# A change to a kernel

A Trainium2 kernel in raw Bass. Each change is traced through the code before it is run; then its result is given, and at the end why.

## The inputs

From the reference program:

~~~python
kernel_name = 'mk_macaron_d1_jaxref_r4_942f94'
_drawn_inputs = setup_inputs
def setup_inputs(seed: int=0):
    np.random.seed(seed)
    _w = jnp.asarray
    def _L0_attn_setup():
        import jax, jax.numpy as jnp
        import numpy as np
        D = 256
        M = 16
        H = D // M
        EPS = 1e-05
        def _rmsnorm(x, w, eps=EPS):
            var = jnp.mean(jnp.square(x), axis=-1, keepdims=True)
            return x * jax.lax.rsqrt(var + eps) * w
        key = jax.random.key(seed)
        ks = jax.random.split(key, 5)
        B, T = (4, 256)
        x = jax.random.normal(ks[0], (B, T, D), dtype=jnp.float32)
        norm_w = jnp.ones((D,), dtype=jnp.float32)
        s = 1.0 / np.sqrt(D)
        W_v = jax.random.uniform(ks[1], (D, D), dtype=jnp.float32, minval=-s, maxval=s)
        W_a = jax.random.uniform(ks[2], (H * M * (M + 1), D), dtype=jnp.float32, minval=-s, maxval=s)
        W_out = jax.random.uniform(ks[3], (D, D), dtype=jnp.float32, minval=-s, maxval=s)
        return {'x': x, 'norm_w': norm_w, 'W_v': W_v, 'W_a': W_a, 'W_out': W_out}
    _L0_attn_in = _L0_attn_setup()
    def _L0_ffn_setup():
        import jax, jax.numpy as jnp
        import numpy as np
        D, H, E, K, S = (256, 512, 8, 2, 1)
        B, L = (4, 512)
        key = jax.random.key(seed)
        ks = jax.random.split(key, 9)
        std = 0.02
        return {'x': jax.random.normal(ks[0], (B, L, D), dtype=jnp.float32), 'router_w': jax.random.normal(ks[1], (E, D), dtype=jnp.float32) * std, 'experts_bias': jnp.zeros((E,), dtype=jnp.float32), 'w1': jax.random.normal(ks[2], (E, D, H), dtype=jnp.float32) * std, 'w3': jax.random.normal(ks[3], (E, D, H), dtype=jnp.float32) * std, 'w2': jax.random.normal(ks[4], (E, H, D), dtype=jnp.float32) * std, 'sw1': jax.random.normal(ks[5], (S, D, H), dtype=jnp.float32) * std, 'sw3': jax.random.normal(ks[6], (S, D, H), dtype=jnp.float32) * std, 'sw2': jax.random.normal(ks[7], (S, H, D), dtype=jnp.float32) * std}
    _L0_ffn_in = _L0_ffn_setup()
    _d = {'L0_attn_x': _L0_attn_in['x'], 'L0_attn_norm_w': _L0_attn_in['norm_w'], 'L0_attn_W_v': _L0_attn_in['W_v'], 'L0_attn_W_a': _L0_attn_in['W_a'], 'L0_attn_W_out': _L0_attn_in['W_out'], 'L0_ffn_router_w': _L0_ffn_in['router_w'], 'L0_ffn_experts_bias': _L0_ffn_in['experts_bias'], 'L0_ffn_w1': _L0_ffn_in['w1'], 'L0_ffn_w3': _L0_ffn_in['w3'], 'L0_ffn_w2': _L0_ffn_in['w2'], 'L0_ffn_sw1': _L0_ffn_in['sw1'], 'L0_ffn_sw3': _L0_ffn_in['sw3'], 'L0_ffn_sw2': _L0_ffn_in['sw2']}
    _x0 = _d['L0_attn_x']
    _d['L0_attn_x'] = jax.random.normal(jax.random.fold_in(jax.random.key(seed), 1), (8, 512, 256), dtype=_x0.dtype)
    del _x0
    return _d
def setup_inputs(seed=0):
    import zlib
    import numpy as np
    out = dict(_drawn_inputs(seed))
    spreads = {'L0_attn_norm_w': (1.0, 0.6), 'L0_ffn_experts_bias': (0.0, 0.8)}
    factors = {'L0_attn_W_v': 3.719,
     'L0_attn_W_a': 7.025,
     'L0_attn_W_out': 3.529,
     'L0_ffn_router_w': 5.204,
     'L0_ffn_w1': 4.477,
     'L0_ffn_w3': 4.433,
     'L0_ffn_w2': 4.428,
     'L0_ffn_sw1': 3.185,
     'L0_ffn_sw3': 3.133,
     'L0_ffn_sw2': 3.151}
    for name, (base, spread) in spreads.items():
        noise = np.random.default_rng([zlib.crc32(name.encode()), seed]).standard_normal(out[name].shape)
        drawn = base * np.exp(spread * noise) if base else spread * noise
        out[name] = jnp.asarray(drawn.astype(out[name].dtype))
    for name, factor in factors.items():
        out[name] = (out[name] * factor).astype(out[name].dtype)
    return out
~~~

## The kernel

This version passes the check below. Parts that the changes do not touch are left out, as marked.

~~~python
from contextlib import ExitStack
import concourse.bass as bass
from concourse import mybir
F32 = mybir.dt.float32
F16 = mybir.dt.float16
I32 = mybir.dt.int32
U32 = mybir.dt.uint32
ALU = mybir.AluOpType
ACT = mybir.ActivationFunctionType
AX = mybir.AxisListType
P = 128
BATCH, TIME, D = 8, 512, 256
STEPS = P // BATCH
TILES = TIME // STEPS
KD = D // P
HID = 512
HC = HID // P
NE = 8
ITEM = 256
SHARED = BATCH * TIME // ITEM
SPARSE = 2 * BATCH * TIME // ITEM + NE - 1
HEADS, M = 16, 16
GATE = M * (M + 1)
ROW = GATE + M
WS = 64.0
AS = 4.0
EPS = 1e-5
WEXP = 2 * (2 * KD * HID + HC * D)
O1H, O1L = 0, KD * HID
# ... lines 30 to 37 stand in the diff
def split_weights_high(act, g, base, raw, parts):
    for n, o_hi in enumerate(parts):
        last = act.activation(g.wf[:, base + o_hi:base + o_hi + PART], raw[:, n * PART:(n + 1) * PART], ACT.Copy, scale=WS)
    return last
def split_weights_low(dve, g, base, raw, parts):
    for n, o_hi in enumerate(parts):
        w = base + o_hi
        last = dve.scalar_tensor_tensor(out=g.wf[:, w + PART:w + 2 * PART], in0=raw[:, n * PART:(n + 1) * PART],
                                        scalar=WS, in1=g.wf[:, w:w + PART], op0=ALU.mult, op1=ALU.subtract)
    return last
# ... lines 48 to 56 left out
def load_inputs(nc, g, a):
    with ExitStack() as ctx:
        sem = lambda n: ctx.enter_context(nc.semaphore(n))
        x_in, small_in, iotas, tri, ident_z, consts, shared_in, shared_hi = map(sem, (
# ... lines 61 to 63 left out
        def _(sp):
# ... lines 65 to 72 left out
            sp.wait_ge(x_in, 16 * BATCH)
        @block.gpsimd
        def _(pool):
# ... lines 76 to 78 left out
                                   a["router_w"][:, k * P:(k + 1) * P].rearrange("e p -> p e")).then_inc(small_in, 16)
                pool.dma_start(g.nw, a["norm_w"].rearrange("(k p) -> p k", p=P)).then_inc(small_in, 16)
            pool.dma_start(g.bias, a["bias"].partition_broadcast(P)).then_inc(small_in, 16)
# ... lines 82 to 98 stand in the diff
            act.activation(g.rw[:, 0], g.rw_raw, ACT.Copy, scale=WS).then_inc(consts, 1)
            act.wait_ge(shared_in, 48)
            split_weights_high(act, g, NE * WEXP, staged(g, NE), ALL_PARTS).then_inc(shared_hi, 1)
        @block.vector
        def _(dve):
# ... lines 104 to 113 stand in the diff
def tile_statistics(g, dve, t, stat):
    dve.bn_stats(g.stats[:, bass.ds(t * 6, 6)], g.x2[:, bass.ds(t * D, D)]).then_inc(stat, 1)
def mean_and_variance(g, dve, stat):
    dve.wait_ge(stat, TILES)
    for t in range(TILES):
        last = dve.bn_aggr(g.mv3[:, t], g.stats[:, t * 6:(t + 1) * 6])
    last.then_inc(stat, 1)
    dve.wait_ge(stat, TILES + 1)
def refined_rsqrt(dve, out, root, value, eps, tmp, then):
    then(dve.reciprocal(out, root))
    then(dve.tensor_tensor(tmp, out, out, ALU.mult))
    then(dve.scalar_tensor_tensor(out=tmp, in0=value, scalar=eps, in1=tmp, op0=ALU.add, op1=ALU.mult))
    then(dve.tensor_scalar(tmp, tmp, -0.5, 1.5, ALU.mult, ALU.add))
# ... lines 127 to 132 stand in the diff
        w = g.work
        rows = [w[:, r * 512:(r + 1) * 512] for r in range(2)]
        xt = [w[:, 1024 + r * 512:1536 + r * 512].bitcast(F16).rearrange("p (l k t) -> p l k t", l=2, k=KD) for r in range(2)]
        hid = [w[:, 2048 + r * 512:2560 + r * 512] for r in range(2)]
        hb = [w[:, 4096 + r * 512:4608 + r * 512].bitcast(F16).rearrange("p (l c t) -> p l c t", l=2, c=2) for r in range(4)]
        yst = [g.late[:, 8192 + r * 512:8704 + r * 512] for r in range(2)]
        gat = [g.late[:, r * D:(r + 1) * D] for r in range(GATHERS)]
        spare = [[w, 0, 1024], [g.late, 8192, 9472], [w, 3072, 4096]]
        def temp(n):
            for s in spare:
                if s[1] + n <= s[2]:
                    s[1] += n
                    return s[0][:, s[1] - n:s[1]]
            raise ValueError("no room")
        logit, best, oh0, oh1 = temp(256), temp(256), temp(256), temp(256)
        besti = temp(256).bitcast(U32)
        chosen = temp(64)
        member = temp(128).bitcast(F16)
        cum, slot_of, prod = temp(256), temp(256), temp(256)
# ... lines 152 to 158 stand in the diff
        gp, up_, yp = (g.psum[:, 0:2], g.psum[:, 2:4], g.psum[:, 4:6])
        tp, rp = g.psum[:, 6], g.psum[:, 7]
        tbank = [b.bitcast(F16).rearrange("p (l k t) -> p l k t", l=2, k=KD) for b in (tp, g.psum[:, 4])]
        router_ps = rp[:, 0:256]
# ... lines 163 to 177 stand in the diff
            stored = sem("stored")
# ... lines 179 to 198 stand in the diff
            def transposes(src, bank, done):
                for l in range(2):
                    for k in range(KD):
                        for s in range(2):
                            last = pe.transpose(bank[:, l, k, s * P:(s + 1) * P], src((s * 2 + l) * D + k * P), g.ident16)
                last.then_inc(done, 1)
            def token_rows(n):
                return lambda c: g.xn16[:, bass.ds(n * 4 * D + c, P)]
            def router_rows(n, par):
                pe.wait_ge(r_lo, n + 1)
# ... lines 209 to 211 left out
            def router(n, par):
                pe.wait_ge(r_xt, n + 1)
                for s in range(2):
                    col = n * 2 * NE + s * NE
                    i = 0
                    for k in range(KD):
                        for lx, lw in ((0, 0), (0, 1), (1, 0)):
                            last = pe.matmul(router_ps[:, bass.ds(col, NE)], xt[par][:, lx, k, s * P:(s + 1) * P],
                                             g.rw[:, lw, k], start=(i == 0), stop=(i == 5))
                            i += 1
                last.then_inc(r_mm, 1)
# ... lines 223 to 229 left out
            router(SHARED - 2, 0)
            router(SHARED - 1, 1)
            def ranks():
# ... lines 233 to 244 stand in the diff
                m = 2 * gi + h
                if h == 0:
                    pe.wait_ge(xt_ok, gi + 1)
                if not (isinstance(gi, int) and gi == 0):
                    pe.wait_ge(hid_ok, m - 1)
                for ps, o_hi, o_lo in ((gp, O1H, O1L), (up_, O3H, O3L)):
                    for c in range(2):
                        i = 0
                        for k in range(KD):
                            for lx, o in ((0, o_hi), (0, o_lo), (1, o_hi)):
                                off = o + k * HID + (2 * h + c) * P
                                last = pe.matmul(ps[:, h, c * ITEM:(c + 1) * ITEM], g.wf[:, bass.ds(wbase + off, P)],
# ... lines 257 to 259 left out
            def down(gi, par, h, wbase):
                m = 2 * gi + h
                pe.wait_ge(h_lo, m + 1)
                i = 0
                for c in range(2):
                    for lh, o in ((0, O2H), (0, O2L), (1, O2H)):
                        for s in range(2):
                            off = o + (2 * h + c) * D
                            last = pe.matmul(yp[:, par, s * D:(s + 1) * D],
                                             hb[2 * par + h][:, lh, c, s * P:(s + 1) * P],
                                             g.wf[:, bass.ds(wbase + off, D)],
                                             start=(h == 0 and i == 0), stop=(h == 1 and c == 1 and lh == 1),
                                             skip_group_check=True)
                            i += 1
                last.then_inc(dn_done, 1)
            def item(gi, par, wu, wd, rows_next, y_free):
                up(gi, par, 0, wu)
                rows_next()
                if wd is not None:
                    y_free()
                    down(gi - 1, 1 - par, 0, wd)
                up(gi, par, 1, wu)
                if wd is not None:
                    down(gi - 1, 1 - par, 1, wd)
            ws = NE * WEXP
            nothing = lambda: None
            shared_rows(0, 0)
            item(0, 0, ws, None, lambda: shared_rows(1, 1), nothing)
# ... lines 288 to 299 stand in the diff
            def expert(par):
                return pe.snap(reg[par], min_val=0, max_val=NE - 1) * WEXP
            pe.wait_ge(slots_ok, 1)
            if first:
                pe.wait_ge(split_lo, len(in_turn))
            else:
                pe.wait_ge(w_back, 16)
# ... lines 307 to 313 stand in the diff
                    load_expert(n + 1, 1 - par)
                item(gi, par, cur, before, ahead, lambda: pe.wait_ge(y_sh, gi - 2))
# ... lines 316 to 332 stand in the diff
                load_expert(n + 1, 0)
# ... lines 334 to 347 stand in the diff
            act.activation(g.std, g.mv3[:, :, 1], ACT.Sqrt, bias=g.eps, scale=1.0).then_inc(std, 1)
            def router(n, par):
                act.wait_ge(r_t, n + 1)
                if not (isinstance(n, int) and n < 2):
                    act.wait_ge(r_mm, n - 1)
                act.activation(xt[par].rearrange("p l k t -> p (l k t)"), tbank[par].rearrange("p l k t -> p (l k t)"),
                               ACT.Copy).then_inc(r_xt, 1)
            def row_high(n, par):
                act.wait_ge(r_rows, n + 1)
                act.activation(xn_part(n, 0), hid[par].rearrange("p (s d) -> p s d", s=2), ACT.Copy).then_inc(r_hi, 1)
# ... lines 358 to 363 left out
            with act.Fori(1, SHARED // 2 - 1) as q:
                router(2 * q, 0)
                row_high(2 * q + 2, 0)
                router(2 * q + 1, 1)
# ... lines 368 to 376 stand in the diff
                    act.wait_ge(g.raw_in[u[1]], 48)
# ... lines 378 to 384 stand in the diff
            def x_high(gi, par, last_up):
                act.wait_ge(t_done, gi + 1)
                if last_up is not None:
                    act.wait_ge(up_done, last_up)
                act.activation(xt[par].rearrange("p l k t -> p (l k t)"), tbank[0].rearrange("p l k t -> p (l k t)"),
                               ACT.Copy).then_inc(xt_ok, 1)
            def half(gi, par, h):
                m = 2 * gi + h
                act.wait_ge(up_done, m + 1)
                if not (isinstance(gi, int) and gi == 0):
                    act.wait_ge(h_lo, m - 1)
                act.activation(hid[h], gp[:, h], ACT.Tanh, scale=0.5 / WS).then_inc(tanh_ok, 1)
            def hid_high(gi, par, h):
                m = 2 * gi + h
                act.wait_ge(hid_ok, m + 1)
# ... lines 400 to 402 left out
            def item(gi, par, nxt, y_copy):
                half(gi, par, 0)
                if nxt:
                    x_high(gi + 1, 1 - par, None if isinstance(gi, int) and gi == 0 else 2 * gi)
                hid_high(gi, par, 0)
                half(gi, par, 1)
                hid_high(gi, par, 1)
                y_copy()
            def y_stage(gi, par, n, first):
                act.wait_ge(dn_done, 2 * gi + 2)
                if not first:
                    act.wait_ge(y_out[par], first_free(n))
                act.activation(yst[par], yp[:, par], ACT.Copy).then_inc(y_sp, 1)
            def first_free(nh):
# ... lines 417 to 448 stand in the diff
                with dve.Fori(0, TILES // 8) as q:
                    for n in range(8):
                        tile_statistics(g, dve, 8 * q + n, stat)
                mean_and_variance(g, dve, stat)
            dve.engine_nop().then_inc(var_ok, 1)
            chain = [0]
            def then(ins):
                ins.then_inc(rt, 1)
                chain[0] += 1
                dve.wait_ge(rt, chain[0])
            dve.wait_ge(std, 1)
            refined_rsqrt(dve, g.rstd, g.std, g.mv3[:, :, 1], EPS, g.ms, then)
            def normalise(n, par):
                for s in range(2):
                    t = 2 * n + s
                    last = dve.tensor_scalar(hid[par][:, s * D:(s + 1) * D], g.x2[:, bass.ds(t * D, D)],
# ... lines 465 to 479 left out
            def best_logits():
# ... lines 481 to 483 left out
                for t in range(TILES):
                    last = dve.max(best3[:, t], logit3[:, t])
                then(last)
            def best_experts():
                for t in range(TILES):
                    last = dve.max_index(besti3[:, t], best3[:, t], logit3[:, t])
# ... lines 490 to 504 left out
            def counts():
# ... lines 506 to 508 left out
                for e in range(NE):
                    last = dve.tensor_tensor_scan(cum3[:, e], tot3[:, e], prod[:, 0:TILES], 0.0, ALU.add, ALU.add)
# ... lines 511 to 518 left out
            def slots():
# ... lines 520 to 528 left out
            def tiles():
                passed3 = passed.rearrange("p (n e) -> p n e", e=NE)
                then(dve.tensor_tensor(passed3, g.iota[:, NE + SHARED:].unsqueeze(2).broadcast_to((P, SPARSE, NE)),
# ... lines 532 to 542 stand in the diff
                dve.scalar_tensor_tensor(out=hid[h], in0=hid[h], scalar=1.0, in1=gp[:, h], op0=ALU.add, op1=ALU.mult).then_inc(s_ok, 1)
                dve.wait_ge(s_ok, m + 1)
                dve.scalar_tensor_tensor(out=hid[h], in0=hid[h], scalar=AS / (2 * WS * WS), in1=up_[:, h],
                                         op0=ALU.mult, op1=ALU.mult).then_inc(hid_ok, 1)
            def hid_low(gi, par, h):
                m = 2 * gi + h
                dve.wait_ge(h_hi, m + 1)
                dve.tensor_tensor(hb[2 * par + h][:, 1].rearrange("p c t -> p (c t)"), hid[h],
                                  hb[2 * par + h][:, 0].rearrange("p c t -> p (c t)"), ALU.subtract).then_inc(h_lo, 1)
            def add_y(gi, n, par):
                dve.wait_ge(dn_done, 2 * gi + 2)
                xs = g.x2[:, bass.ds(n * 2 * D, 2 * D)]
                dve.scalar_tensor_tensor(out=xs, in0=yp[:, par], scalar=0.5 / (WS * AS), in1=xs,
                                         op0=ALU.mult, op1=ALU.add).then_inc(y_sh, 1)
            def item(gi, par, add, extra=(None, None)):
                half(gi, par, 0)
                hid_low(gi, par, 0)
                if extra[0]:
                    extra[0]()
                half(gi, par, 1)
                hid_low(gi, par, 1)
                if add is not None:
                    add_y(gi - 1, add, 1 - par)
                if extra[1]:
                    extra[1]()
            item(0, 0, None, (best_logits, best_experts))
# ... lines 569 to 633 stand in the diff
                for k in range(2):
                    n = 2 * t + k
                    r = n % GATHERS
                    if n >= GATHERS:
                        pool.wait_ge(added, n - GATHERS + 1)
                    pool.indirect_dma_start(gat[r], None, g.outs,
                                            bass.IndirectOffsetOnAxis(ap=g.slot[:, k * TILES + t:k * TILES + t + 1], axis=0)
# ... lines 641 to 648 stand in the diff
                    load_weight(sp, a, KEPT - 1 - n // 3, n % 3, piece[n % 2], piece_in[n % 2])
# ... lines 650 to 681 stand in the diff
                                     g.x[b * STEPS:(b + 1) * STEPS, r * per_round:(r + 1) * per_round]).then_inc(stored, 16)
                sp.wait_ge(stored, 16 * BATCH * (TILES // per_round))
ORDER = [("maximum", 0), ("maximum", 1), ("low_next", 0), ("maximum", 2), ("maximum", 3), ("finish", 0),
# ... lines 685 to 688 left out
def attention(nc, g, a):
    with ExitStack() as ctx:
        def sem(n):
            return ctx.enter_context(nc.semaphore(f"att_{n}"))
# ... lines 693 to 713 left out
        raw = [over[:, r * 512:(r + 1) * 512] for r in range(4)]
        late = g.late.bitcast(F16)
# ... lines 716 to 728 left out
        raw_in = [sem(f"raw_in{r}") for r in range(4)]
# ... lines 730 to 737 left out
        y_out, y_in = sem("y_out"), sem("y_in")
# ... lines 739 to 977 left out
            def then(ins):
                ins.then_inc(rc, 1)
                chain[0] += 1
                dve.wait_ge(rc, chain[0])
# ... lines 982 to 1085 left out
def build(nc, a, out):
    g = Core()
    with ExitStack() as ctx:
        def sb(name, shape, dt):
            return ctx.enter_context(nc.sbuf_tensor(name, shape, dt))[:]
        g.x2 = sb("x_tokens", [P, TILES * D], F32)
        g.x = g.x2.rearrange("p (n d) -> p n d", d=D)
        g.wf = sb("expert_weights", [P, (NE + 1) * WEXP], F16)
        late_words = 2 * KD * HEADS * GATE // 2 + 2 * KD * D
        g.late = sb("gate_weights", [P, late_words], F32)
        g.xn = g.late[:, 0:TILES * D]
        g.xn16 = g.xn.bitcast(F16)
        g.work_words = 6144
        g.work = sb("work", [P, g.work_words], F32)
# ... lines 1100 to 1102 left out
        g.before = sb("before", [P, P], F16)
        g.rw_raw = sb("router_raw", [P, KD, NE], F32)
        g.rw = sb("router_weights", [P, 2, KD, NE], F16)
        g.nw = sb("norm_weights", [P, KD], F32)
# ... lines 1107 to 1113 stand in the diff
        g.mv3 = g.mv.rearrange("p (t c) -> p t c", c=2)
        g.std, g.rstd, g.rms, g.ms, g.hs, g.xa, g.xb, g.hb = (sb(n, [P, TILES], F32) for n in (
            "std", "rstd", "rms", "ms", "hs", "xa", "xb", "hb"))
        g.cw = sb("expert_shares", [P, 2 * TILES], F32)
        g.slot = sb("slots_of_tokens", [P, 2 * TILES], U32)
# ... lines 1119 to 1131 stand in the diff
        ffn(nc, g, "f1", a, None)
        attention(nc, g, a)
        ffn(nc, g, "f2", None, out)
# ... lines 1135 to 1152 left out
~~~

## The check

Each version is built for the chip and then run in the instruction-level simulator with its race detector on. The run must end, and the outputs must be finite and agree with the reference within bounds. A version can fail by a data race, a semaphore race, a deadlock, NaN or inf, wrong values, a read of memory that it has not written, or a refusal by the build. The simulator fills memory that was never written with NaN and refuses most reads of bytes that still belong to an earlier tile. The race detector takes semaphore waits and drains, with what follows from them, as order. Queue order serves between TensorE's matmuls and transposes, except in the row-tile case below; on another engine it does not order a compute instruction's write after an earlier compute instruction's read, whatever the distance. It also counts as data races, when nothing orders them, two engines on one PSUM bank and 32-partition quadrant, reads included; two matmuls from different row tiles of one tiling mode into one bank and quadrant; and two Pool instructions in which different Q7 cores both read or both write the same 16 partitions, the cores being counted from each operand's start partition. A wait on an engine's compute instruction covers its earlier compute instructions. Most reads of SBUF or PSUM bytes last written under another tensor's name are refused, padding included.

## Change 1, to the kernel above

~~~diff
--- before.py
+++ after.py
@@ -30,8 +30,11 @@
 O3H, O3L = 2 * KD * HID, 3 * KD * HID
 O2H, O2L = 4 * KD * HID, 4 * KD * HID + HC * D
 KEPT = 2
-EARLY = 12
-GATHERS = 16
+GATHERS = 12
+ROUND = 8
+SLOT_TILES = SPARSE * ITEM // P
+PAIRS = 2 * TILES
+CHUNK = 16
 PART = KD * HID
 class Core:
     pass
@@ -82,17 +85,20 @@
             pool.memset(g.ident, 0.0).then_inc(ident_z, 1)
             pool.memset(g.ones, 1.0).then_inc(ident_z, 1)
             pool.memset(g.before, 1.0).then_inc(ident_z, 1)
-            pool.memset(g.zeros, 0.0).then_inc(tri, 1)
             pool.memset(g.eps, EPS).then_inc(tri, 1)
             pool.iota(g.iota_i[:, 0:NE], pattern=[[1, NE]], base=0, channel_multiplier=0).then_inc(iotas, 1)
             pool.iota(g.iota_i[:, NE:NE + SHARED], pattern=[[ITEM, SHARED]], base=0, channel_multiplier=0).then_inc(iotas, 1)
-            pool.iota(g.iota_i[:, NE + SHARED:], pattern=[[1, SPARSE]], base=0, channel_multiplier=0).then_inc(iotas, 1)
+            c = NE + SHARED + SPARSE
+            pool.iota(g.iota_i[:, NE + SHARED:c], pattern=[[1, SPARSE]], base=0, channel_multiplier=0).then_inc(iotas, 1)
+            pool.iota(g.iota_i[:, c:c + TILES], pattern=[[P, TILES]], base=-BATCH * TIME // 2,
+                      channel_multiplier=1).then_inc(iotas, 1)
+            pool.iota(g.iota_i[:, c + TILES:c + TILES + P], pattern=[[1, P]], base=0, channel_multiplier=0).then_inc(iotas, 1)
             pool.wait_ge(ident_z, 3)
             pool.affine_select(out=g.ident, in_=g.ident, compare_op=ALU.not_equal, fill=1.0, base=0,
                                pattern=[[-1, P]], channel_multiplier=1).then_inc(tri, 1)
             pool.affine_select(out=g.before, in_=g.before, compare_op=ALU.is_gt, fill=0.0, base=0,
                                pattern=[[1, P]], channel_multiplier=-1).then_inc(tri, 1)
-            pool.wait_ge(tri, 4)
+            pool.wait_ge(tri, 3)
         @block.scalar
         def _(act):
             act.wait_ge(small_in, 16 * (KD + 2))
@@ -104,10 +110,13 @@
             dve.wait_ge(consts, 1)
             dve.scalar_tensor_tensor(out=g.rw[:, 1], in0=g.rw_raw, scalar=WS, in1=g.rw[:, 0],
                                      op0=ALU.mult, op1=ALU.subtract)
-            dve.wait_ge(iotas, 3)
-            dve.tensor_copy(g.iota, g.iota_i)
+            dve.wait_ge(iotas, 5)
+            c = NE + SHARED + SPARSE
+            dve.tensor_copy(g.iota, g.iota_i[:, 0:c])
+            dve.tensor_copy(g.token, g.iota_i[:, c:c + TILES])
+            dve.tensor_copy(g.lanes, g.iota_i[:, c + TILES:c + TILES + P])
             dve.tensor_scalar(g.nws, g.nw, WS, None, ALU.mult)
-            dve.wait_ge(tri, 4)
+            dve.wait_ge(tri, 3)
             dve.tensor_copy(g.ident16, g.ident)
             dve.wait_ge(shared_hi, 1)
             split_weights_low(dve, g, NE * WEXP, staged(g, NE), ALL_PARTS)
@@ -127,6 +136,7 @@
     then(dve.tensor_tensor(out, out, tmp, ALU.mult))
 def ffn(nc, g, tag, a, out):
     first, final = a is not None, out is not None
+    early = 12 if first else 8
     with ExitStack() as ctx:
         def sem(n):
             return ctx.enter_context(nc.semaphore(f"{tag}_{n}"))
@@ -152,7 +162,11 @@
         fills = temp(NE * SHARED)
         ntile, tend, count = temp(NE), temp(NE), temp(NE)
         passed = temp(SPARSE * NE)
-        slot_f, ediff = temp(64), temp(32)
+        ediff = temp(32)
+        slot_f, slot_a, slot_b = (g.late[:, 9472 + n * PAIRS:9472 + (n + 1) * PAIRS] for n in range(3))
+        lane_hot = [v.bitcast(F16).rearrange("p (c l) -> p c l", l=P) for v in (w[:, 0:1024], w[:, 3072:4096])]
+        tile_hot = [g.late[:, 8192 + r * 640:8192 + r * 640 + CHUNK * SLOT_TILES // 2].bitcast(F16).rearrange(
+            "p (c a) -> p c a", a=SLOT_TILES) for r in range(2)]
         logit3, best3, besti3 = (v.rearrange("p (t e) -> p t e", e=NE) for v in (logit, best, besti))
         chosen3 = chosen.rearrange("p (k t) -> p k t", k=2)
         cum3 = cum.rearrange("p (e t) -> p e t", e=NE)
@@ -163,15 +177,14 @@
         def xn_part(n, l):
             return g.xn16[:, bass.ds(n * 4 * D, 4 * D)].rearrange("p (s l d) -> p s l d", s=2, l=2)[:, :, l]
         (stat, var_ok, std, r_rows, r_t, r_xt, r_hi, r_lo, r_mm, rt, diff_ok, e_ok, member_ok, rank_ok, slots_ok,
-         scattered, t_done, xt_ok, up_done, tanh_ok, s_ok, hid_ok, h_hi, h_lo, dn_done, y_sh, y_sp,
+         lanes_ok, tiles_ok, inv_ok, tok_ok, xn_saved, t_done, xt_ok, up_done, tanh_ok, s_ok, hid_ok, h_hi, h_lo, dn_done, y_sh, y_sp,
          added) = map(sem, (
              "stat", "var_ok", "std", "r_rows", "r_t", "r_xt", "r_hi", "r_lo", "r_mm", "rt", "diff_ok", "e_ok",
-             "member_ok", "rank_ok", "slots_ok", "scattered", "t_done", "xt_ok", "up_done",
+             "member_ok", "rank_ok", "slots_ok", "lanes_ok", "tiles_ok", "inv_ok", "tok_ok", "xn_saved", "t_done", "xt_ok", "up_done",
              "tanh_ok", "s_ok", "hid_ok", "h_hi", "h_lo", "dn_done", "y_sh", "y_sp", "added"))
         if first:
-            zeroed, w_saved, split_hi, split_lo, new_stat = map(sem, (
-                "zeroed", "w_saved", "split_hi", "split_lo", "new_stat"))
-            piece_in = [sem("piece_in0"), sem("piece_in1")]
+            w_saved, split_hi, split_lo, new_stat = map(sem, ("w_saved", "split_hi", "split_lo", "new_stat"))
+            piece_in = [g.raw_in[NE - 1], g.raw_in[NE - 2]]
         else:
             w_back = sem("w_back")
         if final:
@@ -179,20 +192,27 @@
         rows_sp = [sem("rows_sp0"), sem("rows_sp1")]
         y_out = [sem("y_out0"), sem("y_out1")]
         gat_in = g.gat_in
-        gathers_before = 0 if first else 2 * TILES // GATHERS
+        def gathers_with(r):
+            return len(range(r, PAIRS, GATHERS))
         piece = [w[:, 0:PART], g.late[:, 8192:8192 + PART]]
         n_whole, n_pieces = NE - KEPT, 3 * KEPT
-        units = {item: [] for item in range(EARLY)}
+        units = {item: [] for item in range(early)}
         for n in range(n_whole):
-            units[3 + n].append(("expert", NE - 1 - n))
+            units[(0, 0, 1, 1, 2, 3)[n]].append(("expert", NE - 1 - n))
         for n in range(n_pieces):
-            units[EARLY - 5 + n if n < 2 else EARLY - 4 + n // 2].append(("piece", n))
-        in_turn = [u for item in range(EARLY) for u in units[item]]
+            units[7 + n // 2].append(("piece", n))
+        in_turn = [u for item in range(early) for u in units[item]]
         def unit(u):
             kind, n = u
             if kind == "expert":
                 return in_turn.index(u), n * WEXP, staged(g, n), ALL_PARTS
             return in_turn.index(u), (KEPT - 1 - n // 3) * WEXP, piece[n % 2], ALL_PARTS[n % 3:n % 3 + 1]
+        slot_f_all = g.late[:, 9472:9472 + SLOT_TILES]
+        def tile_one_hot(eng, c, n):
+            j = c * CHUNK + n
+            t = j % TILES
+            return eng.tensor_scalar(tile_hot[c % 2][:, n], g.lanes[:, 0:SLOT_TILES], slot_a[:, j:j + 1],
+                                     g.token[:, t:t + 1], ALU.is_equal, ALU.mult)
         block = ctx.enter_context(nc.Block())
         @block.tensor
         def _(pe):
@@ -233,12 +253,20 @@
                 pe.wait_ge(member_ok, 1)
                 pe.matmul(rp[:, 0:256], g.before, member, start=True, stop=True)
                 pe.matmul(rp[:, 256:512], g.ones, member, start=True, stop=True).then_inc(rank_ok, 1)
+            def tokens_of_slots(c):
+                pe.wait_ge(lanes_ok, c + 1)
+                pe.wait_ge(tiles_ok, c + 1)
+                for n in range(CHUNK):
+                    last = pe.matmul(rp[:, 0:SLOT_TILES], lane_hot[c % 2][:, n], tile_hot[c % 2][:, n],
+                                     start=(c == 0 and n == 0), stop=((c + 1) * CHUNK == PAIRS and n == CHUNK - 1),
+                                     skip_group_check=True)
+                last.then_inc(inv_ok, 1)
             def shared_rows(gi, n):
                 if not (isinstance(gi, int) and gi == 0):
                     pe.wait_ge(xt_ok, gi)
                 transposes(token_rows(n), tbank[0], t_done)
             def sparse_rows(gi, half, par):
-                pe.wait_ge(rows_sp[par], 16 * (half - EARLY // 2) + 16)
+                pe.wait_ge(rows_sp[par], 32 * (half - early // 2) + 32)
                 pe.wait_ge(xt_ok, gi)
                 transposes(lambda c: rows[par].bitcast(F16)[:, c:c + P], tbank[0], t_done)
             def up(gi, par, h, wbase):
@@ -288,12 +316,18 @@
             item(1, 1, ws, ws, lambda: shared_rows(2, 2), nothing)
             ranks()
             item(2, 0, ws, ws, lambda: shared_rows(3, 3), nothing)
-            with pe.Fori(0, (EARLY - 4) // 2) as q:
-                m, n = 2 * q + 3, 2 * q + 4
-                item(m, 1, ws, ws, lambda: shared_rows(m + 1, m + 1), lambda: pe.wait_ge(y_sh, m - 2))
-                item(n, 0, ws, ws, lambda: shared_rows(n + 1, n + 1), lambda: pe.wait_ge(y_sh, n - 2))
-            gi = EARLY - 1
-            item(gi, 1, ws, ws, lambda: sparse_rows(EARLY, EARLY // 2, 0), lambda: pe.wait_ge(y_sh, gi - 2))
+            for n in range(3, 7):
+                item(n, n % 2, ws, ws, lambda: shared_rows(n + 1, n + 1), lambda: pe.wait_ge(y_sh, n - 2))
+                if n >= 5:
+                    tokens_of_slots(2 * (n - 5))
+                    tokens_of_slots(2 * (n - 5) + 1)
+            if early > 8:
+                with pe.Fori(0, (early - 8) // 2) as q:
+                    m, n = 2 * q + 7, 2 * q + 8
+                    item(m, 1, ws, ws, lambda: shared_rows(m + 1, m + 1), lambda: pe.wait_ge(y_sh, m - 2))
+                    item(n, 0, ws, ws, lambda: shared_rows(n + 1, n + 1), lambda: pe.wait_ge(y_sh, n - 2))
+            gi = early - 1
+            item(gi, 1, ws, ws, lambda: sparse_rows(early, early // 2, 0), lambda: pe.wait_ge(y_sh, gi - 2))
             reg = [pe.alloc_register(f"{tag}_expert{r}") for r in range(2)]
             def load_expert(n, par):
                 pe.reg_load(reg[par], g.texp[0:1, bass.ds(n, 1)])
@@ -307,7 +341,7 @@
             load_expert(0, 0)
             before = ws
             for n in range(3):
-                gi, par = EARLY + n, n % 2
+                gi, par = early + n, n % 2
                 cur = expert(par)
                 def ahead():
                     sparse_rows(gi + 1, (gi + 1) // 2, 1 - par)
@@ -316,17 +350,17 @@
                 before = cur
             with pe.Fori(0, (SPARSE - 5) // 2) as q:
                 n = 2 * q + 3
-                gi = EARLY + n
+                gi = early + n
                 before, cur = expert(0), expert(1)
                 def ahead_of_even():
-                    sparse_rows(gi + 1, q + EARLY // 2 + 2, 0)
+                    sparse_rows(gi + 1, q + early // 2 + 2, 0)
                     load_expert(n + 1, 0)
                 def ahead_of_odd():
-                    sparse_rows(gi + 2, q + EARLY // 2 + 2, 1)
+                    sparse_rows(gi + 2, q + early // 2 + 2, 1)
                     load_expert(n + 2, 1)
                 item(gi, 1, cur, before, ahead_of_even, lambda: pe.wait_ge(y_sp, n - 2))
                 item(gi + 1, 0, expert(0), cur, ahead_of_odd, lambda: pe.wait_ge(y_sp, n - 1))
-            n, gi = SPARSE - 2, EARLY + SPARSE - 2
+            n, gi = SPARSE - 2, early + SPARSE - 2
             before, cur = expert(0), expert(1)
             def ahead_of_last():
                 sparse_rows(gi + 1, (gi + 1) // 2, 0)
@@ -334,14 +368,18 @@
             item(gi, 1, cur, before, ahead_of_last, lambda: pe.wait_ge(y_sp, n - 2))
             last_e = expert(0)
             g0 = gi + 2
-            item(gi + 1, 0, last_e, cur, lambda: shared_rows(g0, EARLY), lambda: pe.wait_ge(y_sp, n - 1))
-            item(g0, 1, ws, last_e, lambda: shared_rows(g0 + 1, EARLY + 1), lambda: pe.wait_ge(y_sp, n))
-            item(g0 + 1, 0, ws, ws, lambda: shared_rows(g0 + 2, EARLY + 2), lambda: pe.wait_ge(y_sp, n + 1))
-            item(g0 + 2, 1, ws, ws, lambda: shared_rows(g0 + 3, EARLY + 3), lambda: pe.wait_ge(y_sp, n + 2))
-            item(g0 + 3, 0, ws, ws, nothing, lambda: pe.wait_ge(y_sh, EARLY + 1))
-            pe.wait_ge(y_sh, EARLY + 2)
-            down(g0 + 3, 0, 0, ws)
-            down(g0 + 3, 0, 1, ws)
+            item(gi + 1, 0, last_e, cur, lambda: shared_rows(g0, early), lambda: pe.wait_ge(y_sp, n - 1))
+            item(g0, 1, ws, last_e, lambda: shared_rows(g0 + 1, early + 1), lambda: pe.wait_ge(y_sp, n))
+            item(g0 + 1, 0, ws, ws, lambda: shared_rows(g0 + 2, early + 2), lambda: pe.wait_ge(y_sp, n + 1))
+            item(g0 + 2, 1, ws, ws, lambda: shared_rows(g0 + 3, early + 3), lambda: pe.wait_ge(y_sp, n + 2))
+            for m in range(3, SHARED - early - 1):
+                item(g0 + m, 1 - m % 2, ws, ws, lambda: shared_rows(g0 + m + 1, early + m + 1),
+                     lambda: pe.wait_ge(y_sh, early + m - 2))
+            m = SHARED - early - 1
+            item(g0 + m, 0, ws, ws, nothing, lambda: pe.wait_ge(y_sh, early + m - 2))
+            pe.wait_ge(y_sh, early + m - 1)
+            down(g0 + m, 0, 0, ws)
+            down(g0 + m, 0, 1, ws)
         @block.scalar
         def _(act):
             act.wait_ge(var_ok, 1)
@@ -368,9 +406,6 @@
                 row_high(2 * q + 3, 1)
             router(SHARED - 2, 0)
             router(SHARED - 1, 1)
-            if first:
-                act.dma_start(g.slots.rearrange("(n p) d -> p n d", p=P),
-                              g.zeros.unsqueeze(1).broadcast_to((P, SPARSE * ITEM // P, D))).then_inc(zeroed, 16)
             def split(u):
                 n, base, raw, parts = unit(u)
                 if u[0] == "expert":
@@ -378,7 +413,7 @@
                     if u[1] + 2 < NE:
                         act.wait_ge(split_lo, in_turn.index(("expert", u[1] + 2)) + 1)
                 else:
-                    act.wait_ge(piece_in[u[1] % 2], 16 * (u[1] // 2 + 1))
+                    act.wait_ge(piece_in[u[1] % 2], 48 + 16 * (u[1] // 2 + 1))
                     if u[1] % 3 == 0:
                         act.wait_ge(split_lo, in_turn.index(("expert", KEPT - 1 - u[1] // 3 + 2)) + 1)
                 split_weights_high(act, g, base, raw, parts).then_inc(split_hi, 1)
@@ -417,32 +452,33 @@
                 return 16 * nh
             nothing = lambda: None
             x_high(0, 0, None)
-            item(0, 0, True, nothing)
-            item(1, 1, True, nothing)
+            for n in range(2):
+                item(n, n, True, nothing)
+                for u in units[n] if first else []:
+                    split(u)
             act.wait_ge(diff_ok, 1)
             act.activation(ediff, ediff, ACT.Exp).then_inc(e_ok, 1)
             if first:
-                for n in range(2, EARLY):
+                for n in range(2, early):
                     item(n, n % 2, True, nothing)
                     for u in units[n]:
                         split(u)
             else:
-                with act.Fori(1, EARLY // 2) as q:
+                with act.Fori(1, early // 2) as q:
                     item(2 * q, 0, True, nothing)
                     item(2 * q + 1, 1, True, nothing)
-            gi = EARLY
+            gi = early
             item(gi, 0, True, nothing)
             item(gi + 1, 1, True, lambda: y_stage(gi, 0, 0, True))
             item(gi + 2, 0, True, lambda: y_stage(gi + 1, 1, 0, True))
             with act.Fori(0, (SPARSE - 3) // 2) as q:
-                b = EARLY + 2 * q + 3
+                b = early + 2 * q + 3
                 item(b, 1, True, lambda: y_stage(b - 1, 0, q + 1, False))
                 item(b + 1, 0, True, lambda: y_stage(b, 1, q + 1, False))
-            gi = EARLY + SPARSE
+            gi = early + SPARSE
             item(gi, 1, True, lambda: y_stage(gi - 1, 0, SPARSE // 2, False))
-            item(gi + 1, 0, True, nothing)
-            item(gi + 2, 1, True, nothing)
-            item(gi + 3, 0, False, nothing)
+            for m in range(1, SHARED - early):
+                item(gi + m, 1 - m % 2, m < SHARED - early - 1, nothing)
         @block.vector
         def _(dve):
             if first:
@@ -532,11 +568,26 @@
                                        tend.unsqueeze(1).broadcast_to((P, SPARSE, NE)), ALU.is_ge))
                 then(dve.tensor_reduce(prod[:, 0:SPARSE], passed3, AX.X, ALU.add))
                 then(dve.tensor_scalar(g.texp, prod[:, 0:SPARSE], NE - 1.0, None, ALU.min))
+            def places():
+                then(dve.tensor_scalar(slot_a, slot_f, 1.0 / P, 0.5 - 0.5 / P, ALU.mult, ALU.subtract))
+                then(dve.tensor_scalar(slot_a, slot_a, 8388608.0, None, ALU.add))
+                then(dve.tensor_scalar(slot_a, slot_a, 8388608.0, None, ALU.subtract))
+                then(dve.scalar_tensor_tensor(out=slot_b, in0=slot_a, scalar=-float(P), in1=slot_f, op0=ALU.mult, op1=ALU.add))
                 dve.engine_nop().then_inc(slots_ok, 1)
-            def split(u):
-                n, base, raw, parts = unit(u)
-                dve.wait_ge(split_hi, n + 1)
-                split_weights_low(dve, g, base, raw, parts).then_inc(split_lo, 1)
+            def one_hots(c):
+                if c >= 2:
+                    dve.wait_ge(inv_ok, c - 1)
+                for n in range(CHUNK):
+                    j = c * CHUNK + n
+                    last = dve.tensor_scalar(lane_hot[c % 2][:, n], g.lanes, slot_b[:, j:j + 1], None, ALU.is_equal)
+                    if n % 2 == 0:
+                        last = tile_one_hot(dve, c, n)
+                last.then_inc(lanes_ok, 1)
+            def decode():
+                dve.wait_ge(inv_ok, PAIRS // CHUNK)
+                then(dve.tensor_scalar(slot_f_all, rp[:, 0:SLOT_TILES], BATCH * TIME / 2.0, None, ALU.add))
+                then(dve.tensor_copy(g.tok, slot_f_all))
+                dve.engine_nop().then_inc(tok_ok, 1)
             def half(gi, par, h):
                 m = 2 * gi + h
                 dve.wait_ge(tanh_ok, m + 1)
@@ -569,65 +620,75 @@
             item(1, 1, 0, (members, None))
             item(2, 0, 1, (shares, counts))
             item(3, 1, 2, (slots, tiles))
-            if first:
-                for n in range(3, EARLY):
-                    if n > 3:
-                        item(n, n % 2, n - 1)
-                    for u in units[n]:
-                        split(u)
-            else:
-                with dve.Fori(2, EARLY // 2) as q:
+            places()
+            item(4, 0, 3, (lambda: one_hots(0), lambda: one_hots(1)))
+            item(5, 1, 4, (None, lambda: one_hots(2)))
+            item(6, 0, 5, (lambda: one_hots(3), decode))
+            item(7, 1, 6)
+            if early > 8:
+                with dve.Fori(4, early // 2) as q:
                     item(2 * q, 0, 2 * q - 1)
                     item(2 * q + 1, 1, 2 * q)
-            item(EARLY, 0, EARLY - 1)
+            item(early, 0, early - 1)
             with dve.Fori(0, (SPARSE - 1) // 2) as q:
-                b = EARLY + 2 * q + 1
+                b = early + 2 * q + 1
                 item(b, 1, None)
                 item(b + 1, 0, None)
-            def combine(t, r, k, cnt):
-                dve.wait_ge(gat_in[r], cnt)
-                xs = g.x2[:, bass.ds(t * D, D)]
-                if k == 1:
-                    dve.wait_ge(added, 2 * t + 1)
-                dve.scalar_tensor_tensor(out=xs, in0=gat[r], scalar=g.cw[:, bass.ds(t + k * TILES, 1)], in1=xs,
-                                         op0=ALU.mult, op1=ALU.add).then_inc(added, 1)
-            def combine_tiles(t, rounds, n0, n1):
-                for n in range(n0, n1):
-                    for k in range(2):
-                        combine(t + n, 2 * n + k, k, 16 * rounds + 16 * gathers_before + 16)
-                    if first:
-                        dve.wait_ge(added, 2 * (t + n) + 2)
-                        tile_statistics(g, dve, t + n, new_stat)
-            b, per_round = EARLY + SPARSE, GATHERS // 2
+            def combine(t):
+                for k in range(2):
+                    n = 2 * t + k
+                    r = n % GATHERS
+                    earlier = n // GATHERS + (0 if first else gathers_with(r))
+                    dve.wait_ge(gat_in[r], 16 * earlier + 16)
+                    xs = g.x2[:, t * D:(t + 1) * D]
+                    if k == 1:
+                        dve.wait_ge(added, n)
+                    dve.scalar_tensor_tensor(out=xs, in0=gat[r], scalar=g.cw[:, t + k * TILES:t + k * TILES + 1], in1=xs,
+                                             op0=ALU.mult, op1=ALU.add).then_inc(added, 1)
+                if first:
+                    dve.wait_ge(added, 2 * t + 2)
+                    tile_statistics(g, dve, t, new_stat)
+            b, per_item = early + SPARSE, 3 if first else 4
             item(b, 1, None)
-            item(b + 1, 0, EARLY)
-            item(b + 2, 1, EARLY + 1)
-            combine_tiles(0, 0, 0, per_round // 2)
-            item(b + 3, 0, EARLY + 2)
-            combine_tiles(0, 0, per_round // 2, per_round)
-            add_y(b + 3, EARLY + 3, 0)
-            with dve.Fori(1, TILES // per_round) as q:
-                combine_tiles(q * per_round, q, 0, per_round)
+            for m in range(1, SHARED - early):
+                item(b + m, 1 - m % 2, early + m - 1)
+                for t in range(per_item * (m - 1), per_item * m):
+                    combine(t)
+            add_y(b + SHARED - early - 1, SHARED - 1, 0)
+            for t in range(per_item * (SHARED - early - 1), TILES):
+                combine(t)
             if first:
                 mean_and_variance(g, dve, new_stat)
         @block.gpsimd
         def _(pool):
+            def split(u):
+                n, base, raw, parts = unit(u)
+                pool.wait_ge(split_hi, n + 1)
+                split_weights_low(pool, g, base, raw, parts).then_inc(split_lo, 1)
+            before_slots = n_whole
+            if first:
+                for u in in_turn[:before_slots]:
+                    split(u)
             pool.wait_ge(slots_ok, 1)
+            for c in range(PAIRS // CHUNK):
+                if c >= 2:
+                    pool.wait_ge(inv_ok, c - 1)
+                for n in range(1, CHUNK, 2):
+                    last = tile_one_hot(pool, c, n)
+                last.then_inc(tiles_ok, 1)
             if first:
-                pool.wait_ge(zeroed, 16)
-            for t in range(TILES):
-                for k in range(2):
-                    pool.indirect_dma_start(g.slots, bass.IndirectOffsetOnAxis(ap=g.slot[:, k * TILES + t:k * TILES + t + 1], axis=0),
-                                            g.xn[:, t * D:(t + 1) * D], None).then_inc(scattered, 16)
-            def store(n, par):
-                first = pool.snap(n * ITEM)
-                pool.wait_ge(y_sp, n + 1)
-                pool.dma_start(g.outs[bass.ds(first, ITEM)].rearrange("(s p) d -> p s d", p=P),
-                               yst[par].rearrange("p (s d) -> p s d", s=2)).then_inc(y_out[par], 16)
-            with pool.Fori(0, SPARSE // 2) as q:
-                store(2 * q, 0)
-                store(2 * q + 1, 1)
-            store(SPARSE - 1, 0)
+                for u in in_turn[before_slots:]:
+                    split(u)
+                pool.wait_ge(split_lo, len(in_turn))
+            pool.wait_ge(tok_ok, 1)
+            pool.wait_ge(xn_saved, 16)
+            for n in range(SPARSE):
+                if n >= 2:
+                    pool.wait_ge(t_done, early + n - 1)
+                for s in range(2):
+                    c = 2 * n + s
+                    pool.indirect_dma_start(rows[n % 2][:, s * D:(s + 1) * D], None, g.xn_dram,
+                                            bass.IndirectOffsetOnAxis(ap=g.tok[:, c:c + 1], axis=0)).then_inc(rows_sp[n % 2], 16)
             pool.wait_ge(y_out[0], 16 * (SPARSE // 2 + 1))
             pool.wait_ge(y_out[1], 16 * (SPARSE // 2))
             for t in range(TILES):
@@ -641,8 +702,11 @@
                                             ).then_inc(gat_in[r], 16)
         @block.sync
         def _(sp):
+            sp.wait_ge(r_lo, SHARED)
+            sp.dma_start(g.xn_dram.rearrange("(t p) d -> p t d", p=P),
+                         g.xn.rearrange("p (t d) -> p t d", d=D)).then_inc(xn_saved, 16)
             if first:
-                sp.wait_ge(slots_ok, 1)
+                sp.wait_ge(inv_ok, PAIRS // CHUNK)
                 for n in range(n_pieces):
                     if n >= 2:
                         sp.wait_ge(split_lo, in_turn.index(("piece", n - 2)) + 1)
@@ -650,32 +714,29 @@
                 sp.wait_ge(split_lo, len(in_turn))
             else:
                 sp.dma_start(g.wf[:, KEPT * WEXP:NE * WEXP], g.w_dram).then_inc(w_back, 16)
-            sp.wait_ge(scattered, 16 * 2 * TILES)
-            def load(n, par, gi):
+            def store(n, par):
                 start = sp.snap(n * ITEM)
-                if not (isinstance(n, int) and n < 2):
-                    sp.wait_ge(t_done, gi - 1)
-                sp.dma_start(rows[par].rearrange("p (s d) -> p s d", s=2),
-                             g.slots[bass.ds(start, ITEM)].rearrange("(s p) d -> p s d", p=P)).then_inc(rows_sp[par], 16)
-            load(0, 0, EARLY)
-            load(1, 1, EARLY + 1)
+                sp.wait_ge(y_sp, n + 1)
+                sp.dma_start(g.outs[bass.ds(start, ITEM)].rearrange("(s p) d -> p s d", p=P),
+                             yst[par].rearrange("p (s d) -> p s d", s=2)).then_inc(y_out[par], 16)
             loops = (SPARSE - 3) // 2
             with sp.Fori(0, loops) as q:
-                n = 2 * q
-                load(n + 2, 0, EARLY + n + 2)
-                load(n + 3, 1, EARLY + n + 3)
+                store(2 * q, 0)
+                store(2 * q + 1, 1)
                 if first:
                     bit = (NE - KEPT) * WEXP // loops
                     sp.dma_start(g.w_dram[:, bass.ds(q * bit, bit)],
                                  g.wf[:, bass.ds(q * bit + KEPT * WEXP, bit)]).then_inc(w_saved, 16)
-            load(SPARSE - 1, 0, EARLY + SPARSE - 1)
+            store(SPARSE - 3, 0)
+            store(SPARSE - 2, 1)
+            store(SPARSE - 1, 0)
             if first:
                 sp.wait_ge(w_saved, 16 * loops)
             if final:
                 sp.wait_ge(y_sh, SHARED)
-                per_round = GATHERS // 2
+                per_round = ROUND
                 for r in range(TILES // per_round):
-                    sp.wait_ge(added, GATHERS * (r + 1))
+                    sp.wait_ge(added, 2 * per_round * (r + 1))
                     for b in range(BATCH):
                         t0 = r * per_round * STEPS
                         sp.dma_start(out[b, t0:t0 + per_round * STEPS].rearrange("(n t) d -> t n d", t=STEPS),
@@ -1107,7 +1168,10 @@
         g.nws = sb("scaled_norm_weights", [P, KD], F32)
         g.bias = sb("router_bias", [P, NE], F32)
         g.eps = sb("eps", [P, 1], F32)
-        g.iota_i = g.work[:, 1024:1024 + NE + SHARED + SPARSE].bitcast(I32)
+        g.iota_i = g.work[:, 1024:1024 + NE + SHARED + SPARSE + TILES + P].bitcast(I32)
+        g.token = sb("token_numbers", [P, TILES], F32)
+        g.lanes = sb("lanes", [P, P], F16)
+        g.tok = sb("tokens_of_slots", [P, SLOT_TILES], U32)
         g.iota = sb("iota", [P, NE + SHARED + SPARSE], F32)
         g.stats = sb("stats", [P, TILES * 6], F32)
         g.mv = sb("mean_var", [P, TILES * 2], F32)
@@ -1119,13 +1183,12 @@
         g.texp = sb("experts_of_tiles", [P, SPARSE], I32)
         g.psum = ctx.enter_context(nc.psum_tensor("psum", [P, 8, 512], F32))[:]
         rows = SPARSE * ITEM
-        g.slots = nc.dram_tensor("slot_rows", (rows, D), F32, kind="Internal").ap()
+        g.xn_dram = nc.dram_tensor("token_rows", (BATCH * TIME, D), F32, kind="Internal").ap()
         g.outs = nc.dram_tensor("slot_outputs", (rows, D), F32, kind="Internal").ap()
         g.w_dram = nc.dram_tensor("split_weights", (P, (NE - KEPT) * WEXP), F16, kind="Internal").ap()
         gd = [nc.dram_tensor(f"gates{r}", (P, HEADS * ROW), F32, kind="Internal").ap() for r in range(2)]
         g.g_dram = gd
         g.y_dram = nc.dram_tensor("head_outputs", (P, STEPS * M), F32, kind="Internal").ap()
-        g.zeros = g.late[:, late_words - D:late_words]
         g.raw_in = {e: ctx.enter_context(nc.semaphore(f"raw_in{e}")) for e in range(KEPT, NE)}
         g.gat_in = [ctx.enter_context(nc.semaphore(f"gat_in{r}")) for r in range(GATHERS)]
         load_inputs(nc, g, a)
~~~

### Trace

1. Hunks in order.
- Constants: `GATHERS` 12, `SLOT_TILES` = 39*256/128 = 78, `PAIRS` 64, `CHUNK` 16.
- `load_inputs`: two new iotas, a longer `iota_i`, new `g.token` and `g.lanes`, `zeros` gone, `tri` now 3.
- `ffn` head: `early` is 12 or 8; `slot_f/slot_a/slot_b` move to `late[9472:9664]`; `lane_hot` and `tile_hot` are added; semaphores are renamed; `piece_in` reuses `raw_in`; `units` is reordered.
- PE: `tokens_of_slots` into bank 7 (`rp`), counts on `rows_sp` of 32 per pair, a longer tail.
- ACT: splits from item 0, loops over `early`.
- DVE: `places`, `one_hots`, `decode`; splits leave; `combine` is unrolled.
- Pool: weight splits, half of the tile one-hots, row gathers from `xn_dram`.
- SP: saves `xn`, loads pieces, stores `outs`.
- `build`: `token`, `lanes`, `tok`, `xn_dram`.

2. Iotas. Offsets are c = 8+16+39 = 63, then 32, then 128, so 223 words, which is the new `iota_i` width. The increments are three plus two, and DVE waits `iotas` 5. `tri` receives eps and two affine_selects, 3, matching both waits. Token values are -2048+128t+p, from -2048 to 2047, all exact in fp16. Nothing wrong here.

3. Temps. `w[0:1024]` holds logit, best, oh0, oh1. `late` takes besti 8192, chosen 8448, member 8512, cum 8640, slot_of 8896, prod 9152 to 9408, the three 8-word ones to 9432, and ediff to 9464. `fills` and `passed` go to `w[3072:3512]`. `tile_hot[1]` spans 8832 to 9456 and `lane_hot[1]` is `w[3072:4096]`. Are the old contents still wanted when Pool or DVE overwrites them? Pool waits `slots_ok`, raised after `places`, whose every step passes through `then`; shares, slots and tiles came earlier on DVE, and ediff's Exp was awaited for the shares (its lines are partly left out). No live temp is visible.

4. One-hot handshake. DVE writes lanes and even tile columns, Pool odd columns, disjoint. PE waits `lanes_ok` c+1 and `tiles_ok` c+1. Reuse at c=2 waits `inv_ok` 1 and at c=3 waits 2, on both engines. Deadlock? PE runs chunks 0 and 1 after item 5. DVE supplied both in item 4, and from DVE PE's item 5 needs only item 4's `h_lo`, `hid_ok` and `y_sh` 3. DVE's `one_hots(2)` closes item 5, after PE could issue its downs. `one_hots(3)` sits in item 6 before half 1, with `inv_ok` 2 available. `decode` waits 4; PE's item 6 needs `h_lo` 12 from item 5, then lanes 4, already sent. Pool's six expert splits wait only for ACT items 0 to 3, which do not need `slots_ok`. No cycle appears.

5. Bank 7. Does PE write `rp` while DVE reads ranks? `lanes_ok` 1 follows slots and tiles on DVE. `decode` reads only after `inv_ok` 4, and no later PE write to bank 7 is printed in that call. The group uses start only at its first matmul, so it accumulates as the Trainium skill's PSUM page describes.

6. Pieces. `piece_in[0]` is `raw_in[7]`, already at 48 from three loads; ACT waits 64, 80, 96 for pieces 0, 2, 4. Could a piece increment meet ACT's earlier wait for 48? SP waits `inv_ok` 4, which needs Pool's tiles, which follow `split_hi` 6, after those waits. `piece[0]` overlies `lane_hot[0]` and `piece[1]` overlies `tile_hot`, both last read by the matmuls counted in `inv_ok`. Ordered.

7. Rows. SP saves `xn` after `r_lo` 16 as row t*128+p, which agrees with the token number. Gather n waits `t_done` early+n-1, exactly item n-2's transposes. Two DMAs of 16 give PE's 32 per use: for n=2, half-early/2 = 1, wait 64; for n=38, 19*32+32 = 640 = 20 uses. In the first call the gather also waits for all splits. The stores cover 0 to 35 in 18 trips, then 36, 37, 38; `y_out[0]` reaches 20 stores and `y_out[1]` 19.

8. Combine. `gat` ends at word 3072, while the remaining shared tokens start at 8*512 = 4096. In the final call m=7 combines tiles 24 to 27 (items 12, 13), after add 14; add 13 lies behind DVE's own `s_ok` waits of that item. Tiles 28 to 31 follow add 15 and several `added` waits. First call: tiles 0 to 8, then 9 to 31. Second use of slot r waits 16*(earlier+1), with `gathers_with(r)` 6 for r<4, else 5, matching n//12 trips. Sound.

9. Pool operands: `scalar_tensor_tensor` and `tensor_scalar` are on SBUF only. The Trainium skill does not refuse these on GpSimd. Both pointer scalars are F32.

10. Arithmetic in `places`. For slot = 128a+l the first line gives a + l/128 - 0.49609375. Adding 8388608 = 2^23 should round to an integer. Does it for every a? With a≥1 the sum is above 2^23, fp32 spacing is 1, and l=0 gives a-0.496, l=127 gives a+0.496, both rounding to a. With a=0 and small l the sum falls below 2^23, where spacing is 0.5. For l=0 the sum is 8388607.50390625; its neighbours are 8388607.5 and 8388608, and the nearer is 8388607.5. Subtracting leaves `slot_a` = -0.5.

11. Extent. Values below -0.25 round to -0.5: l/128 < 0.24609, so l = 0 to 31. From l=32 the value is -0.246 or more and rounds to 0. For slots 0 to 31, `is_equal` of lanes 0..77 against -0.5 is never true, so the `tile_hot` row is all zeros. `slot_b` is 64+slot, but it multiplies zeros, so no other slot is damaged. Column 0, lanes 0 to 31 of `rp` therefore stay 0, and `decode` gives token 2048.

12. Are slots 0 to 31 used? The `slots` body is left out. `g.before` keeps 1 only where j-p > 0, an exclusive rank, and the constant 0.5-0.5/P fits zero-based slots; `outs` also has rows 0 to 9983. So expert 0's first 32 pairs occupy them. They are gathered as the valid row of token 2048, and `outs[0:32]` hold that token's expert output. The 32 real tokens then gather it with their own `cw`. This is finite and wrong, in both ffn calls, and attention takes the first call's error onward.

13. Weighing: no race, cycle or unwritten read was found. The riskiest accesses otherwise, `piece` and `rows` over the one-hots, are closed by the `inv_ok` and `tok_ok` waits. The rounding fault occurs on every schedule, needing only zero-based slots. The forecast is wrong values; the residual doubt is the hidden slot base and how wide the bounds are.

Verdict before the run: it gives wrong values (chance of passing: 13 in 100).

### Result

The version was refused by the build.

~~~text
ValueError: I-5784: Engine Pool is invalid for TensorScalarPtr instruction. Must be DVE. A scalar_tensor_tensor runs only on the Vector engine (DVE), and the compiler refuses the program. Use nc.vector.scalar_tensor_tensor
  line 662, in ffn: @block.gpsimd
  line 671, in _: split(u)
  line 667, in split: split_weights_low(pool, g, base, raw, parts).then_inc(split_lo, 1)
  line 48, in split_weights_low: last = dve.scalar_tensor_tensor(out=g.wf[:, w + PART:w + 2 * PART], in0=raw[:, n * PART:(n + 1) * PART],
~~~

## Trying a fix

The build refuses line 48, a `scalar_tensor_tensor`, because it comes from Pool: lines 662, 671 and 667 lead from the gpsimd block through `split(u)` to `split_weights_low(pool, ...)`. The change set this off by moving `split` from DVE to Pool; step 9 wrongly allowed it. Returning it would undo the move, so Pool must scale `raw` in place, wait, then subtract the high half; ACT's read precedes `split_hi`, reuse follows `split_lo`. Two printed faults lie behind it. Steps 10 to 12 found the rounding: 12582912, 1.5*2^23, keeps every sum where spacing is 1. Also `units` has keys below `early`, 8 in the second call, yet `units[7 + n // 2]` asks for 8 at n=2; pieces are needed only in the first call.

~~~diff
--- before.py
+++ after.py
@@ -184,5 +184,6 @@
              "tanh_ok", "s_ok", "hid_ok", "h_hi", "h_lo", "dn_done", "y_sh", "y_sp", "added"))
         if first:
-            w_saved, split_hi, split_lo, new_stat = map(sem, ("w_saved", "split_hi", "split_lo", "new_stat"))
+            w_saved, split_hi, scaled, split_lo, new_stat = map(sem, (
+                "w_saved", "split_hi", "scaled", "split_lo", "new_stat"))
             piece_in = [g.raw_in[NE - 1], g.raw_in[NE - 2]]
         else:
@@ -200,5 +201,5 @@
         for n in range(n_whole):
             units[(0, 0, 1, 1, 2, 3)[n]].append(("expert", NE - 1 - n))
-        for n in range(n_pieces):
+        for n in range(n_pieces if first else 0):
             units[7 + n // 2].append(("piece", n))
         in_turn = [u for item in range(early) for u in units[item]]
@@ -571,6 +572,6 @@
             def places():
                 then(dve.tensor_scalar(slot_a, slot_f, 1.0 / P, 0.5 - 0.5 / P, ALU.mult, ALU.subtract))
-                then(dve.tensor_scalar(slot_a, slot_a, 8388608.0, None, ALU.add))
-                then(dve.tensor_scalar(slot_a, slot_a, 8388608.0, None, ALU.subtract))
+                then(dve.tensor_scalar(slot_a, slot_a, 12582912.0, None, ALU.add))
+                then(dve.tensor_scalar(slot_a, slot_a, 12582912.0, None, ALU.subtract))
                 then(dve.scalar_tensor_tensor(out=slot_b, in0=slot_a, scalar=-float(P), in1=slot_f, op0=ALU.mult, op1=ALU.add))
                 dve.engine_nop().then_inc(slots_ok, 1)
@@ -665,5 +666,12 @@
                 n, base, raw, parts = unit(u)
                 pool.wait_ge(split_hi, n + 1)
-                split_weights_low(pool, g, base, raw, parts).then_inc(split_lo, 1)
+                whole = raw[:, 0:len(parts) * PART]
+                pool.tensor_scalar(whole, whole, WS, None, ALU.mult).then_inc(scaled, 1)
+                pool.wait_ge(scaled, n + 1)
+                for i, o_hi in enumerate(parts):
+                    hi = base + o_hi
+                    last = pool.tensor_tensor(g.wf[:, hi + PART:hi + 2 * PART], raw[:, i * PART:(i + 1) * PART],
+                                              g.wf[:, hi:hi + PART], ALU.subtract)
+                last.then_inc(split_lo, 1)
             before_slots = n_whole
             if first:
~~~

Pool no longer issues `scalar_tensor_tensor`, and `scaled` reaches n+1 once per unit, in `in_turn` order, before the subtraction reads `raw`. Scaling by 64 is exact short of overflow, so the low halves should agree. The second call no longer asks for a missing key. The larger constant gives tile 0 for slots 0 to 31. One semaphore is added where `GATHERS` freed four. Pool's `tensor_scalar` with pointer scalars and the left-out staging lines remain the main risks. Chance of passing: 68 in 100.

The patched version passed the check.

The pass confirms that the build accepts Pool's in-place scaling, subtraction and one-hots, without a race in the simulator; the patched version was not run on a chip. It cures the refusal and keeps the splits on Pool, giving up the fused step for two passes and a wait. No hunk was tested alone. That in-place scaling is safe rests partly on the left-out `staged`. `units` could instead span twelve items in both calls, which was not run.

## Why change 1 failed

The rule is the builder's and comes from its message: this fused form belongs to the Vector engine. Before the change DVE issued it in both of the printed callers, so the helper was legal there.

Two more rules were broken behind it. A dictionary built over `range(early)` has to hold each key that the same call asks for; the fixed `EARLY` of 12 had assured that. A constant added to round to whole numbers has to keep small negative terms where spacing is 1.

On a chip. The build refuses this version, so no program exists and nothing reaches a chip.

The trace in hindsight. Step 9 went wrong. It allowed both forms on Pool after checking operand memory and the dtype of the pointer scalars, neither of which settles which engine may issue `scalar_tensor_tensor`. The warning was the helper's parameter name, `dve`, filled by `pool`. The other half of step 9, `tensor_scalar` with pointer scalars on Pool, held.

The trace also missed the missing key. Step 1 notes that `early` is 12 or 8 and that `units` is reordered, and step 6 follows the pieces, but no step fills `units` for the second call, where the loop over `n_pieces` was not guarded by `first`.

The arithmetic of steps 10 and 11 recounts correctly. Its effect on the outputs was not run alone, and the pass does not show whether slots are zero-based, on which step 12 rests. Step 13 ranked this fault first, although a build refusal is met before any value.

To carry over. When work moves to another engine through a helper that takes the engine as an argument, open the helper and check each instruction form for that engine; here `scalar_tensor_tensor` is Vector only, though `tensor_tensor` on Pool passed. SBUF operands alone do not make the instruction legal. When a constant becomes a per-call value, build each call's tables by hand as well.
